# A change to a kernel

A Trainium2 kernel in raw Bass. Each change is traced through the code before it is run; then its result is given, and at the end why.

## The inputs

From the reference program:

~~~python
kernel_name = 'mk_xattn_ffn_d2_seqx_r8_1f18a5'
~~~

The reference program's inputs, by name, type and shape:

~~~text
x: float32 [8, 128, 128]
ctx_768: float32 [8, 128, 96]
L0_xattn_Wq: float32 [128, 128]
L0_xattn_bq: float32 [128]
L0_xattn_Wkv: float32 [256, 96]
L0_xattn_bkv: float32 [256]
L0_xattn_Wo: float32 [128, 128]
L0_xattn_bo: float32 [128]
L0_ffn_router_w: float32 [8, 128]
L0_ffn_expert_fc: float32 [8, 128, 512]
L0_ffn_expert_proj: float32 [8, 128, 512]
L1_xattn_Wq: float32 [128, 128]
L1_xattn_bq: float32 [128]
L1_xattn_Wk: float32 [96, 128]
L1_xattn_bk: float32 [128]
L1_xattn_Wv: float32 [96, 128]
L1_xattn_bv: float32 [128]
L1_xattn_Wo: float32 [128, 128]
L1_xattn_bo: float32 [128]
L1_ffn_Wg: float32 [128, 8]
L1_ffn_bg: float32 [8]
L1_ffn_W1: float32 [8, 128, 256]
L1_ffn_b1: float32 [8, 256]
L1_ffn_W2: float32 [8, 256, 128]
L1_ffn_b2: float32 [8, 128]
~~~

## The kernel

This version passes the check below. Parts that the changes do not touch are left out, as marked.

~~~python
import concourse.bass as bass
from concourse import mybir
from contextlib import ExitStack
import math
B, L, D = 8, 128, 128
M, DC = 128, 96
H, DH = 16, 8
E = 8
F0, F1 = 4 * D, 2 * D
N = B * L
P = 128
C0, C1 = F0 // P, F1 // P
HB = B // 2
# ... lines 14 to 16 left out
SCALE = float(DH) ** -0.5
# ... lines 18 to 23 left out
TRR = 4
FLOOR = 2.0 ** -96
# ... lines 26 to 32 stand in the diff
def columns(sizes):
    at, out = 0, {}
# ... lines 35 to 38 left out
A_AT, A_N = columns(A_COLS)
R_AT, R_N = columns(R_COLS)
def build(nc, x_in, ctx_in, wa_in, wr_in, fc_in, proj_in, w1_in, w2_in, b2_in, out):
# ... lines 42 to 47 left out
    with ctx:
        def sb(name, shape, dt=fp32):
            return ctx.enter_context(nc.sbuf_tensor(name, shape, dt))
        def sem(name):
            return ctx.enter_context(nc.semaphore(name))
        ident = sb("ident", [P, P])
        ones_bf = sb("ones_bf", [P, P], bf16)
        ones = sb("ones", [P, P])
        before = sb("before", [P, P], bf16)
        shift_row = sb("shift_row", [P, 1])
        first_use = sb("first_use", [P, 1])
        bk4 = sb("bk4", [P, 4])
        zero_rows = sb("zero_rows", [H, N // 2])
        minus_half = sb("minus_half", [P, B])
        rank_down = sb("rank_down", [P, E])
        earlier = sb("earlier", [P, E, E, HB])
# ... lines 64 to 67 left out
        ctxT = sb("ctxT", [DC, B * M])
        fc = sb("fc", [P, E, F0])
# ... lines 70 to 73 left out
        def wcol(layer, name):
            if layer == 0 and name in A_AT:
                lo, hi = A_AT[name]
                return wa[:, lo:hi]
            lo, hi = R_AT[name + str(layer) if name in ("wo", "bo") else name]
            return wr[:, lo:hi]
        xr = sb("xr", [P, B, D])
        xn = sb("xn", [P, B, D + 1])
        xT = sb("xT", [P, N])
        q4 = sb("q4", [P, 4, N])
        k4 = sb("k4", [P, 4, N])
# ... lines 85 to 98 left out
        qk_sums = sb("qk_sums", [P, 7])
# ... lines 100 to 112 left out
        base = sb("base", [P, 2, E])
# ... lines 114 to 125 left out
        dense = work[:, 0:2048].rearrange("p (i n) -> p i n", i=4)
# ... lines 127 to 134 left out
        ps = ctx.enter_context(nc.psum_tensor("ps", [P, 8, 512], fp32))
        s_wa, s_wq, s_wr = sem("s_wa"), sem("s_wq"), sem("s_wr")
        s_x = [sem(f"s_x{h}") for h in range(2)]
        s_ctx = [sem(f"s_ctx{h}") for h in range(2)]
        s_fc, s_b2, s_zero = sem("s_fc"), sem("s_b2"), sem("s_zero")
        s_w12 = [sem(f"s_w12_{e}") for e in range(E)]
        scattered = [sem(f"scattered{h}") for h in range(2)]
        pool_const = sem("pool_const")
        dve_const = sem("dve_const")
# ... lines 144 to 150 stand in the diff
        k_ps, k_sb, v_ps, v_sb, q_ps, q_sb = (sem(n) for n in ("k_ps", "k_sb", "v_ps", "v_sb", "q_ps", "q_sb"))
        guard_in, guard_cnt, guard_tot, guard_sb, nan_known, ot_guarded = (
            sem(n) for n in ("guard_in", "guard_cnt", "guard_tot", "guard_sb", "nan_known", "ot_guarded"))
        s_ps, s_top, top_clip, m_ps, m_sb = (sem(n) for n in ("s_ps", "s_top", "top_clip", "m_ps", "m_sb"))
        t_row = [sem(f"t_row{i}") for i in range(TRR)]
        st_ps, p_clamp = sem("st_ps"), sem("p_clamp")
        o_ps, o_sb, t_ps, att_sb, a_ps, ot_sb, y_ps = (
            sem(n) for n in ("o_ps", "o_sb", "t_ps", "att_sb", "a_ps", "ot_sb", "y_ps"))
        lg_ps, oh_rdy, cum_ps, slot_rdy, eid_rdy = (
            sem(n) for n in ("lg_ps", "oh_rdy", "cum_ps", "slot_rdy", "eid_rdy"))
        xsT_ps, xsT_sb, fc_rdy, h_ps, h_relu, h_sq, yt_ps, yt_sb = (
            sem(n) for n in ("xsT_ps", "xsT_sb", "fc_rdy", "h_ps", "h_relu", "h_sq", "yt_ps", "yt_sb"))
        lg1_ps, lg1_sub, lg1_exp, gates_rdy, b2_added = (
            sem(n) for n in ("lg1_ps", "lg1_sub", "lg1_exp", "gates_rdy", "b2_added"))
        up_ps, hT_rdy, dn_ps, x_exp = (sem(n) for n in ("up_ps", "hT_rdy", "dn_ps", "x_exp"))
        s_out = sem("s_out")
        xs_in = [[sem(f"xs_in{h}_{i}") for i in range(len(XS_PARTS))] for h in range(2)]
        b_done = sem("b_done")
        y_out = [[sem(f"y_out{h}_{i}") for i in range(YR)] for h in range(2)]
        tok_rdy, tok_base = sem("tok_rdy"), sem("tok_base")
        gathered = [sem(f"gathered{h}") for h in range(2)]
        CONSTS = 7
# ... lines 173 to 178 left out
        O_DONE.update({16: 5, 18: 6, 20: 7})
        O_T = {2 * b + 8: b for b in range(5)}
# ... lines 181 to 189 stand in the diff
        LN_BANK = [[4, 4], [1, 2], [0, None], [0, 6]]
        LG_BANK = (1, 7)
        B2_STEP = {0: ((0, 0),), 1: ((0, 1),), 2: ((0, 2),), 7: ((0, 3), (0, 4)), 8: ((0, 5), (0, 6)), 9: ((0, 7), (1, 0)),
                   10: ((1, 1), (1, 2)), 11: ((1, 3), (1, 4)), 12: ((1, 5), (1, 6)), 13: ((1, 7),)}
        B2_DONE = lambda idx: sum(len(B2_STEP.get(i, ())) for i in range(idx + 1))
# ... lines 195 to 198 left out
        RING = [{}, {}]
        for layer in range(2):
            for n in range(STEPS):
                m = n - LAG
                if layer == 1 and n == 7:
                    for i in range(4, 8):
                        RING[1]["q", i] = len(RING[1])
                if 0 <= m < 2 * B:
# ... lines 207 to 215 stand in the diff
        ring_no = lambda layer, what: len(RING[0]) * layer + RING[layer][what] + 1
        XT_NO = lambda k, half: 2 * k + half + 1 - (k == 3)
        block = ctx.enter_context(nc.Block())
        @block.sync
        def _(sp):
            sp.dma_start(ctxT[:, 0:512], ctx_in[:, 0:512]).then_inc(s_ctx[0], 16)
            sp.dma_start(wa[:, 0:A_FIRST], wa_in[:, 0:A_FIRST]).then_inc(s_wa, 16)
            sp.dma_start(xr[:, HB:B, :], x_in.rearrange("(b t) d -> t b d", t=L)[:, HB:B, :]).then_inc(s_x[1], 16)
# ... lines 224 to 259 stand in the diff
            sp.wait_ge(zero_rdy, 1)
            sp.dma_start(q4[DH:P:32, :, 0:N // 2], zero_rows[:]).then_inc(q_zeroed, 16)
            def slots_in(h):
                sp.wait_ge(scattered[h], 16 * HB)
                for i, (lo, hi) in enumerate(XS_PARTS):
                    sp.dma_start(xs[:, HT * h + lo:HT * h + hi, :],
                                 slots_x[h].rearrange("(t p) d -> p t d", p=P)[:, lo:hi, :]).then_inc(xs_in[h][i], 16)
            def outputs_in(h):
                for i in range(YR):
                    sp.wait_ge(y_out[h][i], 16 * ((HT + YR - 1 - i) // YR))
                sp.dma_start(yg[:, HB * h:HB * h + HB, :],
                             moe_y[h][0:HB * L, :].rearrange("(b p) d -> p b d", p=P)).then_inc(gathered[h], 16)
# ... lines 272 to 278 stand in the diff
            sp.wait_ge(yt_ps, TILES)
            shift_rows(1)
            expert_weights(E - 1)
            for half in range(2):
                sp.wait_ge(x_exp, E * (half + 1))
                sp.wait_ge(b2_added, E * (half + 1))
                sp.dma_start(out.rearrange("(b t) d -> t b d", t=L)[:, 4 * half:4 * half + 4, :],
                             xr[:, 4 * half:4 * half + 4, :]).then_inc(s_out, 16)
            sp.wait_ge(s_out, 32)
        @block.gpsimd
        def _(pool):
            count = [0]
            def link(ins):
                count[0] += 1
                ins.then_inc(pool_chain, 1)
                pool.wait_ge(pool_chain, count[0])
            nc.gpsimd.memset(ones[:], 1.0).then_inc(ones_rdy, 1)
            pool.wait_ge(ones_rdy, 1)
            nc.gpsimd.affine_select(out=ident[:], in_=ones[:], pattern=[[-1, P]], compare_op=ALU.is_equal,
                                    fill=0.0, base=0, channel_multiplier=1).then_inc(pool_const, 1)
            nc.gpsimd.memset(minus_half[:], -0.5).then_inc(pool_const, 1)
            nc.gpsimd.memset(xs[:, :, 0:D], 0.0).then_inc(pool_const, 1)
            nc.gpsimd.iota(rank_down[:], pattern=[[-1, E]], base=E, channel_multiplier=0,
                           allow_small_or_imprecise_dtypes=True).then_inc(pool_const, 1)
            nc.gpsimd.iota(tile_at[:], pattern=[[P, HT]], base=0, channel_multiplier=0,
                           allow_small_or_imprecise_dtypes=True).then_inc(pool_const, 1)
            nc.gpsimd.iota(full_at[:], pattern=[[P, HB]], base=0, channel_multiplier=0,
                           allow_small_or_imprecise_dtypes=True).then_inc(pool_const, 1)
            nc.gpsimd.iota(xs[:, :, D].rearrange("p (h t) -> p h t", h=2), pattern=[[0, 2], [P, HT]], base=HB * L,
# ... lines 308 to 320 stand in the diff
                nc.gpsimd.tensor_tensor(rstd[:, sl], ve[:, sl], minus_half[:, sl], ALU.pow).then_inc(ln_rstd, 1)
            def add_bo(layer, half):
                pool.wait_ge(s_wr, 16)
                pool.wait_ge(ln_norm, 4 * layer + half + 1)
                sl = slice(4 * half, 4 * half + 4)
                nc.gpsimd.tensor_tensor(xr[:, sl, :], xr[:, sl, :],
# ... lines 327 to 333 stand in the diff
            def scatter(b):
                pool.indirect_dma_start(slots_x[b // HB], bass.IndirectOffsetOnAxis(slot_i[:, b:b + 1], 0),
                                        xn[:, b, :], None).then_inc(scattered[b // HB], 16)
# ... lines 337 to 358 left out
            for j in range(4 * B):
# ... lines 360 to 367 left out
                pool.wait_ge(b_done, ring_no(1, ("st", j)))
# ... lines 369 to 371 left out
        def _(act):
            act.dma_start(xr[:, 0:HB, :], x_in.rearrange("(b t) d -> t b d", t=L)[:, 0:HB, :]).then_inc(s_x[0], 16)
            act.dma_start(wa[:, A_FIRST:A_N], wa_in[:, A_FIRST:A_N]).then_inc(s_wq, 16)
            act.wait_ge(ones_rdy, 1)
            nc.scalar.activation(first_use[:], ones[:, 0:1], ACT.Identity)
            count = [0]
            def link(ins):
                count[0] += 1
                ins.then_inc(act_chain, 1)
                act.wait_ge(act_chain, count[0])
# ... lines 382 to 405 stand in the diff
                act.wait_ge(v_ps, 2 + half + 1)
                src = ps[:, V_BANK[1][half], :].rearrange("p (q g x) -> p q g x", g=4, x=16)
                dst = vaug[:].rearrange("p b (c j g) x -> p (b c) j g x", c=2, j=2)
                for j in range(2):
# ... lines 410 to 429 stand in the diff
            def attention(layer):
                def exp(j):
# ... lines 432 to 434 left out
                    nc.scalar.activation(PT[:, j % PTR, :], ps[:, ring_at(layer, ("st", j)), :], ACT.Exp,
                                         scale=SCALE).then_inc(b_done, 1)
# ... lines 437 to 445 left out
                    nc.scalar.activation(osb[:, b % 2, :], ps[:, 6, 0:256], ACT.Copy).then_inc(o_sb, 1)
                for n in range(STEPS):
# ... lines 448 to 468 stand in the diff
                        guard_evac()
                    if n in O_DONE:
# ... lines 471 to 483 left out
                sl = slice(4 * half, 4 * half + 4)
                nc.scalar.activation(pr[:, sl, :], lg[:, sl, :], ACT.Exp, scale=1.0 / TEMP).then_inc(lg1_exp, 1)
# ... lines 486 to 496 stand in the diff
                if t >= 2:
                    act.wait_ge(h_ps, t - 1)
                nc.scalar.activation(fcb[:, t % 2, :], fc[:, bass.ds(expert, 1), :].rearrange("p a f -> p (a f)"),
                                     ACT.Copy).then_inc(fc_rdy, 1)
            act.wait_ge(eid_rdy, 1)
            act.wait_ge(s_fc, 32)
# ... lines 503 to 521 left out
            for idx in range(2 * E):
                e = idx % E
                act.wait_ge(s_w12[e], 32)
                for c in range(C1):
# ... lines 526 to 528 left out
                    nc.scalar.activation(hT[:, idx % 2, c, :], ps[:, UP_BANK[idx % 2][c], :], ACT.Gelu,
                                         bias=w1[:, e, F1 + c:F1 + c + 1]).then_inc(hT_rdy, 1)
# ... lines 531 to 535 left out
        def _(dve):
            count = [0]
            def link(ins):
                count[0] += 1
                ins.then_inc(dve_chain, 1)
                dve.wait_ge(dve_chain, count[0])
# ... lines 542 to 551 left out
            def ln_normalise(k, half):
                dve.wait_ge(ln_rstd, 2 * k + half + 1)
                if k == 2:
                    dve.wait_ge(scattered[half], 16 * HB)
# ... lines 556 to 561 left out
            def v_evac(half):
                dve.wait_ge(v_ps, half + 1)
                src = ps[:, V_BANK[0][half], :].rearrange("p (q g x) -> p q g x", g=4, x=16)
                dst = vaug[:].rearrange("p b (c j g) x -> p (b c) j g x", c=2, j=2)
# ... lines 566 to 569 left out
            def attention(layer):
# ... lines 571 to 578 left out
                def norm(n, b):
# ... lines 580 to 586 left out
                    nc.vector.tensor_tensor(
# ... lines 588 to 590 left out
                        ALU.mult).then_inc(att_sb, 1)
# ... lines 592 to 595 left out
                    ins = nc.vector.tensor_scalar(OT[:, b, :], ps[:, 7, 256:384], wcol(layer, "bv"), None, ALU.add)
                    ins.then_inc(ot_sb, 1)
                def guarded(half):
                    dve.wait_ge(ot_sb, BB(1, 4 * half + 3))
                    sl = slice(4 * half, 4 * half + 4)
                    nc.vector.copy_predicated(OT[:, sl, :], nan_any[:, 0:1].unsqueeze(2).to_broadcast([P, 4, L]),
                                              vmean[:, sl].unsqueeze(2).to_broadcast([P, 4, L])).then_inc(ot_guarded, 1)
# ... lines 603 to 654 left out
            def guard_count():
                dve.wait_ge(b_done, ring_no(1, ("q", 7)))
                link(nc.vector.tensor_tensor(tn2[:], qk_sums[:], qk_sums[:], ALU.not_equal))
                nc.vector.tensor_reduce(nan_rows[:], tn2[:], axis=AX, op=ALU.add).then_inc(guard_cnt, 1)
            def guard_means():
                dve.wait_ge(guard_sb, 1)
                nc.vector.tensor_scalar(vmean[:], gsb[:, 0:B], 1.0 / M, wcol(1, "bv"), ALU.mult, ALU.add).then_inc(nan_known, 1)
                nc.vector.tensor_scalar(nan_any[:], gsb[:, B:B + 1], 0.5, None, ALU.is_gt).then_inc(nan_known, 1)
                dve.wait_ge(nan_known, 2)
            def tokens(h):
                for i in range(len(XS_PARTS)):
                    dve.wait_ge(xs_in[h][i], 16)
                nc.vector.tensor_copy(tok_i[:, HT * h:HT * h + HT], xs[:, HT * h:HT * h + HT, D]).then_inc(tok_rdy, 1)
# ... lines 668 to 697 left out
            def gate_values(half):
# ... lines 699 to 704 left out
                nc.vector.tensor_tensor(gates[:, sl, :], gates[:, sl, :], gsum[:, sl].unsqueeze(2).to_broadcast([P, 4, E]),
                                        ALU.mult).then_inc(gates_rdy, 1)
# ... lines 707 to 718 left out
            def place_slots(h):
                bs = slice(HB * h, HB * h + HB)
                link(nc.vector.tensor_tensor(oh2[:, bs, :], ps[:, ROUTE, 64:96].rearrange("p (b e) -> p b e", e=E),
                                             base[:, h, :].unsqueeze(1).to_broadcast([P, HB, E]), ALU.add))
                link(nc.vector.tensor_tensor(oh2[:, bs, :], oh2[:, bs, :], oh[:, bs, :], ALU.mult))
                link(nc.vector.tensor_reduce(slot_f[:, bs], oh2[:, bs, :], axis=AX, op=ALU.add))
                nc.vector.tensor_copy(slot_i[:, bs], slot_f[:, bs]).then_inc(slot_rdy, 1)
            def place_experts(h):
                link(nc.vector.tensor_tensor(cmp[:, h], base[:, h, :].unsqueeze(1).to_broadcast([P, HT, E]),
                                             tile_at[:].unsqueeze(2).to_broadcast([P, HT, E]), ALU.is_le))
                ts = slice(HT * h, HT * h + HT)
                link(nc.vector.tensor_reduce(eid_f[:, ts], cmp[:, h], axis=AX, op=ALU.add))
                nc.vector.tensor_scalar(eid[:, ts], eid_f[:, ts], 1.0, None, ALU.subtract).then_inc(eid_rdy, 1)
            def place(h):
                place_bases(h)
# ... lines 734 to 739 stand in the diff
            nc.vector.tensor_scalar(bk4[:], wcol(0, "bk"), shift_row[:, 0:1], None, ALU.subtract).then_inc(dve_const, 1)
# ... lines 741 to 759 left out
            def y_evac(t):
# ... lines 761 to 764 left out
                nc.vector.tensor_copy(ys[:, t % YR, :], ps[:, Y_BANK, 0:D]).then_inc(yt_sb, 1)
            xsT_evac(0)
            for t in range(TILES):
# ... lines 768 to 772 left out
                nc.vector.tensor_tensor(h2[:, t % 2, :], hr[:, t % 2, :], hr[:, t % 2, :], ALU.mult).then_inc(h_sq, 1)
# ... lines 774 to 793 left out
            for idx in range(2 * E):
# ... lines 795 to 801 left out
                for i in range(4):
                    b = 4 * half + i
                    ins = nc.vector.scalar_tensor_tensor(xr[:, b, :], ps[:, DN_BANK[idx % 2], 128 * i:128 * i + 128],
# ... lines 805 to 819 left out
                for h, x in B2_STEP.get(idx, ()):
                    for b in range(4 * h, 4 * h + 4):
                        ins = nc.vector.scalar_tensor_tensor(xr[:, b, :], b2[:, x, :], gates[:, b, x:x + 1], xr[:, b, :],
                                                             ALU.mult, ALU.add)
                    ins.then_inc(b2_added, 1)
                    if (h, x) == B2_STEP[idx][0] and len(B2_STEP[idx]) > 1 and B2_STEP[idx][1][0] == h:
                        dve.wait_ge(b2_added, B2_DONE(idx) - 1)
# ... lines 827 to 835 stand in the diff
                    b = 4 * half + i
                    ins = mm(ps[:, V_BANK[layer][half], 128 * i:128 * i + 128], ctxT[:, M * b:M * b + M],
                             wcol(layer, "wv")[0:DC, :], start=True, stop=True)
                ins.then_inc(v_ps, 1)
            def ln_transpose(k, half):
                pe.wait_ge(ln_norm, 2 * k + half + 1)
# ... lines 842 to 905 stand in the diff
                        pe.wait_ge(s_top, SB(layer, 2 * n - 2))
# ... lines 907 to 913 stand in the diff
                        pe.wait_ge(t_row[b % TRR], 16 * ((BB(layer, b) - 1) // TRR + 1))
                    if ring_no(layer, ("st", 2 * m + 1)) > 3:
                        pe.wait_ge(b_done, ring_no(layer, ("st", 2 * m + 1)) - 3)
                def score(n, i, k):
                    b, u = divmod(n, 2)
                    r = 32 * (2 * u + i)
                    ins = mm(ps[:, S_BANK(layer, 2 * n + i), P * k:P * k + P], q4[r:r + 32, k, L * b:L * b + L],
                             k4[r:r + 32, k, M * b:M * b + M], start=True, stop=True, tile_position=(r, 0))
                    if k == 3:
                        ins.then_inc(s_ps, 1)
                def score_t(m, i, k):
                    b, u = divmod(m, 2)
# ... lines 926 to 930 left out
                def top_transpose(b):
# ... lines 932 to 935 left out
                    if b == 0 and layer == 0:
                        pe.wait_ge(q_sb, 3)
# ... lines 938 to 944 left out
                def values(j):
# ... lines 946 to 948 left out
                    if layer == 0:
                        pe.wait_ge(b_done, ring_no(0, ("st", j)))
# ... lines 951 to 980 left out
                def out_proj(half):
# ... lines 982 to 988 stand in the diff
                        pe.wait_ge(ot_guarded, half + 1)
                    for i in range(4):
                        ins = mm(ps[:, y_bank(layer, half), 128 * i:128 * i + 128], OT[:, 4 * half + i, :], wcol(layer, "wo"),
                                 start=True, stop=True)
                    ins.then_inc(y_ps, 1)
                for n in range(STEPS):
# ... lines 995 to 1019 left out
                    for u in VALUE_UNITS.get(n, ()):
                        values(2 * u)
                        values(2 * u + 1)
                    if layer == 1 and n == 11:
                        pe.wait_ge(guard_in, 1)
                        pe.wait_ge(guard_cnt, 1)
                        mm(ps[:, 6, 256:256 + B], wcol(1, "wv")[0:DC, :], ctxsum[:], start=True, stop=True)
                        mm(ps[:, 6, 256 + B:256 + B + 1], ones[:], nan_rows[:], start=True, stop=True).then_inc(guard_tot, 1)
                    if n in O_T and not grouped(n):
# ... lines 1029 to 1039 stand in the diff
                        ln_transpose(3, 0)
                    if layer == 1 and n == 20:
# ... lines 1042 to 1048 left out
            def gate_scores(half):
                pe.wait_ge(ln_xT, XT_NO(3, half))
# ... lines 1051 to 1054 left out
            def expert_up(idx):
                half, e = divmod(idx, E)
                if idx == 0:
                    pe.wait_ge(b_done, ring_no(1, ("st", 4 * B - 1)))
# ... lines 1059 to 1065 left out
            def expert_down(idx):
# ... lines 1067 to 1072 left out
                for i in range(4):
                    for c in range(C1):
                        ins = mm(ps[:, DN_BANK[idx % 2], P * i:P * i + P], hT[:, idx % 2, c, P * i:P * i + P], w2[:, e, c, :],
                                 start=(c == 0), stop=(c == C1 - 1))
                ins.then_inc(dn_ps, 1)
# ... lines 1078 to 1084 stand in the diff
                    b = HB * h + i
                    ins = mm(ps[:, ROUTE, E * i:E * i + E], xT[:, L * b:L * b + L], wcol(0, "rw"), start=True, stop=True)
                ins.then_inc(lg_ps, 1)
            def ranks(h):
                pe.wait_ge(oh_rdy, h + 1)
                mine = oh[:, HB * h:HB * h + HB, :]
                mm(ps[:, ROUTE, 64:96], before[:], mine.rearrange("p b e -> p (b e)"), start=True, stop=False)
                for b in range(HB - 1):
                    mm(ps[:, ROUTE, 64 + E * (b + 1):96].rearrange("p (b e) -> p b e", e=E), ones_bf[:],
                       mine[:, b:b + 1, :].to_broadcast([P, HB - 1 - b, E]), start=False, stop=(b == HB - 2))
                for b in range(HB):
                    ins = mm(ps[:, ROUTE, 96:104], ones_bf[:], mine[:, b, :], start=(b == 0), stop=(b == HB - 1))
                ins.then_inc(cum_ps, 1)
            pe.wait_ge(ones_rdy, 1)
            for i in range(12):
                mm(ps[:, 7, 0:P], ones[:], ones[:], start=True, stop=True)
# ... lines 1101 to 1114 stand in the diff
            v_proj(1, 1)
            ln_transpose(1, 1)
            def xs_transpose(t):
# ... lines 1118 to 1122 left out
                nc.tensor.transpose(ps[:, XT_BANK, 0:P], xs[:, t, 0:D], ident[:]).then_inc(xsT_ps, 1)
# ... lines 1124 to 1144 left out
            for t in range(TILES):
# ... lines 1146 to 1154 left out
                if t == 1:
                    ranks(1)
# ... lines 1157 to 1163 stand in the diff
            for idx in range(2 * E):
                expert_down(idx)
# ... lines 1166 to 1172 left out
def kernel(**inputs):
# ... lines 1174 to 1176 left out
    def get(name):
        return np.asarray(inputs[name])
    def rows(a):
        out = np.zeros((P, a.shape[1]), a.dtype)
        out[:a.shape[0]] = a
        return out
    def spaced(a):
        out = np.zeros((a.shape[0], 4, 4, 32), a.dtype)
        out[..., 0:DH] = a.reshape(a.shape[0], 4, 4, DH)
        return out.reshape(a.shape[0], 512)
    def groups(a):
        return a.reshape(a.shape[0], 4, 4, DH).transpose(0, 2, 3, 1).reshape(a.shape[0], D)
    def bias4(a):
        out = np.zeros((4, 32, 4), a.dtype)
        out[:, 0:DH, :] = a.reshape(4, 4, DH).transpose(1, 2, 0)
        return out.reshape(P, 4)
    def spread(a):
        return np.broadcast_to(a[None, :], (P, a.shape[0]))
    vperm = np.array([DH * (4 * k + 2 * c + j) + d for c in range(2) for k in range(4) for j in range(2) for d in range(DH)])
    kv = get("L0_xattn_Wkv").reshape(H, 2, DH, DC)
    bkv = get("L0_xattn_bkv").reshape(H, 2, DH)
# ... lines 1198 to 1203 stand in the diff
        wk=groups(rows(get("L1_xattn_Wk"))), wv=rows(get("L1_xattn_Wv")[:, vperm]), wq=groups(get("L1_xattn_Wq")),
        bq=groups(get("L1_xattn_bq")[None]).T,
        wq4=spaced(get("L1_xattn_Wq")), bq4=bias4(get("L1_xattn_bq")),
        bk=groups(get("L1_xattn_bk")[None]).T, bv=get("L1_xattn_bv")[vperm][:, None],
        wo1=get("L1_xattn_Wo")[vperm], bo1=spread(get("L1_xattn_bo")), wg=get("L1_ffn_Wg"), bg=spread(get("L1_ffn_bg")))
    arrays = dict(
        x=get("x").reshape(N, D),
        ctxT=get("ctx_768").reshape(B * M, DC).T,
        wa=np.concatenate([layer0[n] for n in A_COLS], axis=1),
        wr=np.concatenate([rest[n] for n in R_COLS], axis=1),
        fc=get("L0_ffn_expert_fc").transpose(1, 0, 2),
# ... lines 1215 to 1227 left out
~~~

## The check

Each version is built for the chip and then run in the instruction-level simulator with its race detector on. The run must end, and the outputs must be finite and agree with the reference within bounds. A version can fail by a data race, a semaphore race, a deadlock, NaN or inf, wrong values, a read of memory that it has not written, or a refusal by the build. The simulator fills memory that was never written with NaN and refuses most reads of bytes that still belong to an earlier tile.

## Change 1, to the kernel above

~~~diff
--- before.py
+++ after.py
@@ -26,7 +26,7 @@
 FLOOR_SHIFT = -CLAMP + 96 * math.log(2.0) / SCALE
 GATE_EPS = 1e-9
 LN_EPS = 1e-5
-A_COLS = dict(wk=512, wv=128, bk=4, bv=1, bq=4, wq=512)
+A_COLS = dict(wk=512, wv=128, bk=4, bv=1, bq=4, wq=512, wkd=128, bkd=1, wqd=128, bqd=1)
 R_COLS = dict(wo0=128, bo0=128, rw=8, wk=128, wv=128, wq=128, bq=1, wq4=512, bq4=4, bk=1, bv=1, wo1=128, bo1=128,
               wg=8, bg=8)
 A_FIRST = 512 + 128 + 4 + 1
@@ -144,7 +144,8 @@
         ones_rdy, v_clear = sem("ones_rdy"), sem("v_clear")
         zero_rdy, q_zeroed = sem("zero_rdy"), sem("q_zeroed")
         k_in = [sem(f"k_in{h}") for h in range(2)]
-        q_in = [sem(f"q_in{h}") for h in range(2)]
+        q_in = sem("q_in")
+        kb_in, qb_in, k_fill, q_fill = sem("kb_in"), sem("qb_in"), sem("k_fill"), sem("q_fill")
         dve_chain, act_chain, pool_chain = sem("dve_chain"), sem("act_chain"), sem("pool_chain")
         ln_var, ln_rstd, ln_norm, ln_tr, ln_xT = (sem(n) for n in ("ln_var", "ln_rstd", "ln_norm", "ln_tr", "ln_xT"))
         bo_added = sem("bo_added")
@@ -181,9 +182,8 @@
         O_T.update({17: 5, 19: 6, 21: 7})
         A_T = {10: 0, 12: 1, 14: 2, 15: 3, 17: 4, 18: 5, 20: 6, 22: 7}
         grouped = lambda n: n % 2 == 0 and n <= 2 * B
-        Q_STEP = {4: (4,), 5: (5,), 6: (6, 7)}
         FLIP = 2 * (1 - LAG % 2)
-        K_BANK = [[0, 1, 2, 3, 4, 5, 6, 3], [0, 1]]
+        K_BANK = [[0, 1, 2, 3, 4], [0, 1]]
         S_BANK = lambda layer, j: j if layer == 1 and j < 6 else j % 3
         Q_BANK = [[5, 6, 7, 3], [2]]
         V_BANK = [[5, 6], [7, 6]]
@@ -207,9 +207,8 @@
                     RING[layer]["st", 2 * m] = len(RING[layer])
                 if 0 <= m < 2 * B:
                     RING[layer]["st", 2 * m + 1] = len(RING[layer])
-                if layer == 0:
-                    for i in Q_STEP.get(n, ()):
-                        RING[0]["q", i] = len(RING[0])
+                if layer == 0 and n == 4:
+                    RING[0]["q"] = len(RING[0])
                 if layer == 1 and n == 6:
                     RING[1]["ln"] = len(RING[1])
         ring_at = lambda layer, what: 3 + RING[layer][what] % 3
@@ -224,36 +223,42 @@
             sp.dma_start(ctxT[:, 512:1024], ctx_in[:, 512:1024]).then_inc(s_ctx[1], 16)
             sp.dma_start(wr[:], wr_in).then_inc(s_wr, 16)
             sp.dma_start(proj[:], proj_in).then_inc(s_fc, 16)
-            sp.wait_ge(pool_const, CONSTS)
-            sp.wait_ge(tok_base, 1)
-            for h in range(2):
+            def zero_slots(h):
+                sp.wait_ge(pool_const, CONSTS)
+                sp.wait_ge(tok_base, 1)
                 sp.dma_start(slots_x[h].rearrange("(t p) d -> p t d", p=P),
                              xs[:, HT * h:HT * h + HT, :]).then_inc(s_zero, 16)
-            sp.dma_start(fc[:], fc_in).then_inc(s_fc, 16)
             def shift_rows(layer):
                 for b in range(B):
                     sp.wait_ge(m_sb, BB(layer, b))
                     sp.dma_start(q4[DH:P:32, :, L * b:L * b + L], mT[:, b % TRR, :]).then_inc(t_row[b % TRR], 16)
                     if layer == 1 and b >= 1:
                         expert_weights(b - 1)
+                    if layer == 0 and b == 1:
+                        sp.wait_ge(q_fill, 1)
+                        sp.wait_ge(b_done, ring_no(0, "q"))
+                        spread(q4, 3, 1, qb_in)
+                        sp.dma_start(fc[:], fc_in).then_inc(s_fc, 16)
+                    if layer == 0 and b in (3, 4):
+                        zero_slots(b - 3)
             def expert_weights(e):
                 sp.dma_start(w1[:, e, :], w1_in[:, e, :]).then_inc(s_w12[e], 16)
                 sp.dma_start(w2[:, e], w2_in[:, e]).then_inc(s_w12[e], 16)
             def keys_in(h):
-                sp.wait_ge(k_sb, 8 + h + 1)
+                sp.wait_ge(k_sb, 5 + h + 1)
                 if h == 1:
                     sp.wait_ge(st_ps, 4 * B)
                 spread(k4, h, h, k_in[h])
-            def queries_in(h):
-                if h == 0:
-                    sp.wait_ge(q_sb, 5)
-                else:
-                    sp.wait_ge(b_done, ring_no(1, ("q", 1)))
-                spread(q4, 2 + h, h, q_in[h], 4 - 2 * h)
-            def spread(dst, i, h, landed, groups=4):
-                for g in range(groups):
+            def queries_in():
+                sp.wait_ge(q_sb, 5)
+                spread(q4, 2, 0, q_in)
+            def spread(dst, i, h, landed):
+                for g in range(4):
                     sp.dma_start(dst[32 * g:32 * g + DH, :, 512 * h:512 * h + 512],
                                  dense[32 * g:32 * g + 32, i, :]).then_inc(landed, 16)
+            sp.wait_ge(k_fill, 1)
+            sp.wait_ge(k_sb, 5)
+            spread(k4, 1, 1, kb_in)
             shift_rows(0)
             keys_in(0)
             keys_in(1)
@@ -272,7 +277,7 @@
             slots_in(0)
             slots_in(1)
             outputs_in(0)
-            queries_in(0)
+            queries_in()
             outputs_in(1)
             sp.dma_start(b2[:], b2_in).then_inc(s_b2, 16)
             sp.wait_ge(fc_rdy, TILES)
@@ -308,13 +313,6 @@
                            channel_multiplier=1, allow_small_or_imprecise_dtypes=True).then_inc(tok_base, 1)
             nc.gpsimd.iota(xn[:, :, D].rearrange("p (h b) -> p h b", h=2), pattern=[[0, 2], [L, HB]], base=0,
                            channel_multiplier=1, allow_small_or_imprecise_dtypes=True)
-            link(nc.gpsimd.memset(earlier[:], float(P)))
-            nc.gpsimd.affine_select(out=earlier[:], in_=earlier[:], pattern=[[1, E], [-1, E], [0, HB]],
-                                    compare_op=ALU.is_gt, fill=0.0, base=0, channel_multiplier=0).then_inc(pool_const, 1)
-            link(nc.gpsimd.memset(ones_bf[:], 1.0))
-            link(nc.gpsimd.affine_select(out=before[:], in_=ones_bf[:], pattern=[[1, P]], compare_op=ALU.is_gt,
-                                         fill=0.0, base=0, channel_multiplier=-1))
-            nc.gpsimd.memset(zero_rows[:], 0.0).then_inc(zero_rdy, 1)
             def rsqrt(k, half):
                 pool.wait_ge(ln_var, 2 * k + half + 1)
                 sl = slice(4 * half, 4 * half + 4)
@@ -327,7 +325,15 @@
                                         wcol(layer, "bo").unsqueeze(1).to_broadcast([P, 4, D]),
                                         ALU.add).then_inc(bo_added, 1)
             rsqrt(0, 0)
+            link(nc.gpsimd.memset(earlier[:], float(P)))
+            nc.gpsimd.affine_select(out=earlier[:], in_=earlier[:], pattern=[[1, E], [-1, E], [0, HB]],
+                                    compare_op=ALU.is_gt, fill=0.0, base=0, channel_multiplier=0).then_inc(pool_const, 1)
+            link(nc.gpsimd.memset(ones_bf[:], 1.0))
+            link(nc.gpsimd.affine_select(out=before[:], in_=ones_bf[:], pattern=[[1, P]], compare_op=ALU.is_gt,
+                                         fill=0.0, base=0, channel_multiplier=-1))
             rsqrt(0, 1)
+            nc.gpsimd.memset(q4[:, :, 512:1024], 0.0).then_inc(q_fill, 1)
+            nc.gpsimd.memset(zero_rows[:], 0.0).then_inc(zero_rdy, 1)
             add_bo(0, 0)
             add_bo(0, 1)
             rsqrt(1, 0)
@@ -382,24 +388,31 @@
             def ln_evac(k, half):
                 act.wait_ge(ln_tr, 2 * k + half + 1)
                 if k == 1 and half == 0:
-                    act.wait_ge(q_ps, 8)
+                    act.wait_ge(q_ps, 5)
                 if k == 2:
                     act.wait_ge(lg_ps, half + 1)
                 if k == 3 and half == 0:
-                    act.wait_ge(q_ps, 13)
+                    act.wait_ge(q_ps, 10)
                 nc.scalar.activation(xT[:, 512 * half:512 * half + 512], ps[:, LN_BANK[k][half], :],
                                      ACT.Copy).then_inc(ln_xT, 1)
             def ln_evac_ring():
                 act.wait_ge(ln_tr, 6)
                 act.wait_ge(lg_ps, 2)
                 nc.scalar.activation(xT[:, 512:1024], ps[:, ring_at(1, "ln"), :], ACT.Copy).then_inc(b_done, 1)
-            def keys_evac(layer, i):
-                act.wait_ge(k_ps, 8 * layer + i + 1)
-                half, k = divmod(i, 4)
-                nc.scalar.activation(k4[:, k, 512 * half:512 * half + 512], ps[:, K_BANK[layer][i], :], ACT.Identity,
-                                     bias=bk4[:, k:k + 1]).then_inc(k_sb, 1)
+            def keys_evac(i):
+                act.wait_ge(k_ps, i + 1)
+                nc.scalar.activation(k4[:, i, 0:512], ps[:, K_BANK[0][i], :], ACT.Identity,
+                                     bias=bk4[:, i:i + 1]).then_inc(k_sb, 1)
+            def second_keys_evac():
+                act.wait_ge(k_ps, 5)
+                nc.scalar.activation(dense[:, 1, :], ps[:, K_BANK[0][4], :], ACT.Identity,
+                                     bias=wcol(0, "bkd")).then_inc(k_sb, 1)
+            def second_queries_evac():
+                act.wait_ge(q_ps, 5)
+                nc.scalar.activation(dense[:, 3, :], ps[:, ring_at(0, "q"), :], ACT.Identity,
+                                     bias=wcol(0, "bqd")).then_inc(b_done, 1)
             def dense_keys_evac(half):
-                act.wait_ge(k_ps, 8 + half + 1)
+                act.wait_ge(k_ps, 5 + half + 1)
                 nc.scalar.activation(dense[:, half, :], ps[:, K_BANK[1][half], :], ACT.Identity, bias=wcol(1, "bk"),
                                      accum_out=qk_sums[:, half:half + 1]).then_inc(k_sb, 1)
             def values_evac(half):
@@ -410,20 +423,19 @@
                     ins = nc.scalar.activation(dst[:, 8 * half:8 * half + 8, j, :, 8 * j:8 * j + 8],
                                                src[:, :, :, 8 * j:8 * j + 8], ACT.Copy)
                 ins.then_inc(v_sb, 1)
-            def queries_evac(layer, i):
-                act.wait_ge(q_ps, 8 * layer + i + 1)
-                half, k = divmod(i, 4)
-                nc.scalar.activation(q4[:, k, 512 * half:512 * half + 512], ps[:, Q_BANK[layer][i], :], ACT.Identity,
-                                     bias=wcol(layer, "bq")[:, k:k + 1]).then_inc(q_sb, 1)
+            def queries_evac(i):
+                act.wait_ge(q_ps, i + 1)
+                nc.scalar.activation(q4[:, i, 0:512], ps[:, Q_BANK[0][i], :], ACT.Identity,
+                                     bias=wcol(0, "bq")[:, i:i + 1]).then_inc(q_sb, 1)
             def dense_queries_evac():
-                act.wait_ge(q_ps, 9)
+                act.wait_ge(q_ps, 6)
                 nc.scalar.activation(dense[:, 2, :], ps[:, Q_BANK[1][0], :], ACT.Identity, bias=wcol(1, "bq"),
                                      accum_out=qk_sums[:, 2:3]).then_inc(q_sb, 1)
-            def queries_evac_ring(layer, i):
-                act.wait_ge(q_ps, 5 * layer + i + 1)
-                nc.scalar.activation(q4[:, i % 4, 512:1024], ps[:, ring_at(layer, ("q", i)), :], ACT.Identity,
-                                     bias=wcol(layer, "bq4" if layer else "bq")[:, i % 4:i % 4 + 1],
-                                     accum_out=qk_sums[:, i - 1:i] if layer else None).then_inc(b_done, 1)
+            def queries_evac_ring(i):
+                act.wait_ge(q_ps, i + 3)
+                nc.scalar.activation(q4[:, i - 4, 512:1024], ps[:, ring_at(1, ("q", i)), :], ACT.Identity,
+                                     bias=wcol(1, "bq4")[:, i - 4:i - 3],
+                                     accum_out=qk_sums[:, i - 1:i]).then_inc(b_done, 1)
             def guard_evac():
                 act.wait_ge(guard_tot, 1)
                 nc.scalar.activation(gsb[:], ps[:, 6, 256:256 + B + 1], ACT.Copy).then_inc(guard_sb, 1)
@@ -448,21 +460,19 @@
                     m = n - LAG
                     if layer == 1 and n == 7:
                         for i in range(4, 8):
-                            queries_evac_ring(1, i)
+                            queries_evac_ring(i)
                     if 0 <= m < 2 * B:
                         exp(2 * m)
                     if n % 2 == 0 and 2 <= n <= 2 * B:
                         top_evac(n // 2 - 1)
                     if 0 <= m < 2 * B:
                         exp(2 * m + 1)
-                    if layer == 0 and n < 2:
-                        keys_evac(0, 4 + 2 * n)
-                        keys_evac(0, 5 + 2 * n)
+                    if layer == 0 and n == 0:
+                        second_keys_evac()
                     if layer == 0 and n == 2:
                         ln_evac(0, 1)
-                    if layer == 0:
-                        for i in Q_STEP.get(n, ()):
-                            queries_evac_ring(0, i)
+                    if layer == 0 and n == 4:
+                        second_queries_evac()
                     if layer == 1 and n == 6:
                         ln_evac_ring()
                     if layer == 1 and n == 11:
@@ -486,11 +496,11 @@
             act.wait_ge(s_wa, 16)
             act.wait_ge(dve_const, 1)
             for i in range(3):
-                keys_evac(0, i)
+                keys_evac(i)
             ln_evac(0, 0)
-            keys_evac(0, 3)
+            keys_evac(3)
             for i in range(4):
-                queries_evac(0, i)
+                queries_evac(i)
             attention(0)
             def fc_copy(t):
                 expert = act.value_load(eid[0:1, t:t + 1], min_val=0, max_val=E - 1)
@@ -734,6 +744,9 @@
                 place_slots(h)
             dve.wait_ge(pool_const, 1)
             link(nc.vector.tensor_reduce(shift_row[:], ident[:, DH:P:32], axis=AX, op=ALU.add))
+            nc.vector.tensor_scalar(k4[:, :, 512:1024].rearrange("p a (r n) -> p a r n", n=P),
+                                    ones[:].unsqueeze(1).unsqueeze(1).to_broadcast([P, 4, 4, P]), shift_row[:, 0:1], -1.0,
+                                    ALU.mult, ALU.mult).then_inc(k_fill, 1)
             dve.wait_ge(s_x[0], 16)
             ln_stats(0, 0)
             dve.wait_ge(s_wa, 16)
@@ -827,9 +840,11 @@
         @block.tensor
         def _(pe):
             mm = nc.tensor.matmul
-            def k_proj(layer, i):
-                half, k = divmod(i, 4) if layer == 0 else (i, 0)
-                mm(ps[:, K_BANK[layer][i], :], wcol(layer, "wk")[0:DC, P * k:P * k + P],
+            def k_proj(i):
+                mm(ps[:, K_BANK[0][i], :], wcol(0, "wk")[0:DC, P * i:P * i + P], ctxT[:, 0:512],
+                   start=True, stop=True).then_inc(k_ps, 1)
+            def dense_keys(layer, half):
+                mm(ps[:, K_BANK[0][4] if layer == 0 else K_BANK[1][half], :], wcol(layer, "wk" if layer else "wkd")[0:DC, :],
                    ctxT[:, 512 * half:512 * half + 512], start=True, stop=True).then_inc(k_ps, 1)
             def v_proj(layer, half):
                 for i in range(4):
@@ -842,64 +857,58 @@
                 for i in range(4):
                     ins = nc.tensor.transpose(ps[:, LN_BANK[k][half], 128 * i:128 * i + 128], xn[:, 4 * half + i, 0:D], ident[:])
                 ins.then_inc(ln_tr, 1)
-            def q_proj(layer, i):
-                half, k = divmod(i, 4) if layer == 0 else (i, 0)
-                if k == 0:
-                    pe.wait_ge(ln_xT, 4 * layer + half + 1)
-                mm(ps[:, Q_BANK[layer][i], :], wcol(layer, "wq")[:, P * k:P * k + P], xT[:, 512 * half:512 * half + 512],
+            def q_proj(i):
+                if i == 0:
+                    pe.wait_ge(ln_xT, 1)
+                mm(ps[:, Q_BANK[0][i], :], wcol(0, "wq")[:, P * i:P * i + P], xT[:, 0:512],
                    start=True, stop=True).then_inc(q_ps, 1)
+            def dense_queries():
+                pe.wait_ge(ln_xT, 5)
+                mm(ps[:, Q_BANK[1][0], :], wcol(1, "wq"), xT[:, 0:512], start=True, stop=True).then_inc(q_ps, 1)
             def second_half(layer, n):
                 if layer == 0 and n == 0:
                     pe.wait_ge(ln_xT, 1)
                     pe.wait_ge(s_ctx[1], 16)
-                    k_proj(0, 4)
-                    pe.wait_ge(q_sb, 1)
-                    k_proj(0, 5)
-                if layer == 0 and n == 1:
-                    pe.wait_ge(q_sb, 2)
-                    k_proj(0, 6)
-                    pe.wait_ge(q_sb, 4)
-                    k_proj(0, 7)
+                    dense_keys(0, 1)
                 if layer == 0 and n == 2:
                     pe.wait_ge(k_sb, 5)
                     ln_transpose(0, 1)
-                    pe.wait_ge(k_sb, 6)
+                    pe.wait_ge(q_sb, 1)
                     v_proj(0, 0)
                 if layer == 0 and n == 3:
-                    pe.wait_ge(k_sb, 7)
+                    pe.wait_ge(q_sb, 2)
                     v_proj(0, 1)
-                if layer == 0:
-                    for i in Q_STEP.get(n, ()):
-                        query(0, i)
+                if layer == 0 and n == 4:
+                    pe.wait_ge(b_done, ring_no(0, "q") - 3)
+                    mm(ps[:, ring_at(0, "q"), :], wcol(0, "wqd"), xT[:, 512:1024], start=True, stop=True).then_inc(q_ps, 1)
                 if layer == 1 and n == 6:
                     pe.wait_ge(b_done, ring_no(1, "ln") - 3)
                     pe.wait_ge(ln_norm, 6)
                     for i in range(4):
                         ins = nc.tensor.transpose(ps[:, ring_at(1, "ln"), 128 * i:128 * i + 128], xn[:, 4 + i, 0:D], ident[:])
                     ins.then_inc(ln_tr, 1)
-            def query(layer, i):
-                pe.wait_ge(b_done, ring_no(layer, ("q", i)) - 3)
-                mm(ps[:, ring_at(layer, ("q", i)), :], wcol(layer, "wq4" if layer else "wq")[:, P * (i - 4):P * (i - 4) + P], xT[:, 512:1024],
-                   start=True, stop=True).then_inc(q_ps, 1)
             def second_queries():
                 pe.wait_ge(b_done, ring_no(1, "ln"))
                 for i in range(4, 8):
-                    query(1, i)
+                    pe.wait_ge(b_done, ring_no(1, ("q", i)) - 3)
+                    mm(ps[:, ring_at(1, ("q", i)), :], wcol(1, "wq4")[:, P * (i - 4):P * (i - 4) + P], xT[:, 512:1024],
+                       start=True, stop=True).then_inc(q_ps, 1)
             def attention(layer):
                 def scores(n):
                     b, u = divmod(n, 2)
-                    if u == 0 and b % 4 == 0:
-                        if layer == 1:
-                            pe.wait_ge(k_in[b // 4], 64)
-                            pe.wait_ge(q_zeroed, 16)
-                        else:
-                            pe.wait_ge(k_sb, b + 4)
-                        if b == 4:
-                            pe.wait_ge(b_done, ring_no(layer, ("q", 7)))
-                        elif layer == 1:
-                            pe.wait_ge(q_in[0], 64)
-                        else:
-                            pe.wait_ge(q_sb, 4)
+                    if layer == 0 and n == 0:
+                        pe.wait_ge(k_sb, 4)
+                        pe.wait_ge(q_sb, 4)
+                    if layer == 0 and n == 8:
+                        pe.wait_ge(kb_in, 64)
+                        pe.wait_ge(qb_in, 64)
+                    if layer == 1 and n == 0:
+                        pe.wait_ge(k_in[0], 64)
+                        pe.wait_ge(q_zeroed, 16)
+                        pe.wait_ge(q_in, 64)
+                    if layer == 1 and n == 8:
+                        pe.wait_ge(k_in[1], 64)
+                        pe.wait_ge(b_done, ring_no(1, ("q", 7)))
                     if layer == 1 and n == 3:
                         pe.wait_ge(s_top, SB(layer, 1))
                     elif n >= (4 if layer else 1):
@@ -907,7 +916,7 @@
                 def scores_t(m):
                     b, u = divmod(m, 2)
                     if m == 0 and layer == 0:
-                        pe.wait_ge(k_sb, 8)
+                        pe.wait_ge(k_sb, 5)
                         pe.wait_ge(ln_xT, 2)
                         pe.wait_ge(v_sb, 1)
                     if u == 0:
@@ -982,7 +991,7 @@
                     pe.wait_ge(s_wr, 16)
                     pe.wait_ge(s_top, SB(layer, 4 * B - 3 + half))
                     if layer == 0 and half == 1:
-                        pe.wait_ge(k_sb, 10)
+                        pe.wait_ge(k_sb, 7)
                     if layer == 0:
                         pe.wait_ge(ot_sb, BB(0, 4 * half + 3))
                     else:
@@ -1029,11 +1038,11 @@
                         o_transpose(n, O_T[n])
                     if layer == 0 and n == 16:
                         pe.wait_ge(s_top, SB(0, 4 * B - 1))
-                        k_proj(1, 0)
+                        dense_keys(1, 0)
                     if layer == 0 and n == 17:
                         ln_transpose(1, 0)
                     if layer == 0 and n == 18:
-                        k_proj(1, 1)
+                        dense_keys(1, 1)
                         ranks(0)
                     if layer == 1 and n == 18:
                         pe.wait_ge(s_top, SB(1, 4 * B - 2))
@@ -1078,7 +1087,7 @@
             def router(h):
                 pe.wait_ge(ln_xT, 3 + h)
                 if h == 0:
-                    pe.wait_ge(k_sb, 9)
+                    pe.wait_ge(k_sb, 6)
                 if h == 1:
                     pe.wait_ge(eid_rdy, 1)
                 for i in range(HB):
@@ -1101,14 +1110,14 @@
             pe.wait_ge(s_ctx[0], 16)
             pe.wait_ge(s_wa, 16)
             for i in range(4):
-                k_proj(0, i)
+                k_proj(i)
             pe.wait_ge(pool_const, 1)
             ln_transpose(0, 0)
             pe.wait_ge(s_wq, 16)
             for i in range(3):
-                q_proj(0, i)
+                q_proj(i)
             pe.wait_ge(k_sb, 4)
-            q_proj(0, 3)
+            q_proj(3)
             attention(0)
             pe.wait_ge(slot_rdy, 1)
             v_proj(1, 0)
@@ -1157,7 +1166,7 @@
                 if t == 17:
                     ln_transpose(2, 0)
                 if t == 18:
-                    q_proj(1, 0)
+                    dense_queries()
             down(TILES - 1)
             pe.wait_ge(yt_sb, TILES)
             attention(1)
@@ -1198,6 +1207,8 @@
     layer0 = dict(
         wk=spaced(rows(kv[:, 0].reshape(D, DC).T)), wv=rows(kv[:, 1].reshape(D, DC)[vperm].T),
         wq=spaced(get("L0_xattn_Wq").T), bq=bias4(get("L0_xattn_bq")),
+        wkd=groups(rows(kv[:, 0].reshape(D, DC).T)), bkd=groups(bkv[:, 0].reshape(1, D)).T,
+        wqd=groups(get("L0_xattn_Wq").T), bqd=groups(get("L0_xattn_bq")[None]).T,
         bk=bias4(bkv[:, 0].reshape(D)), bv=bkv[:, 1].reshape(D)[vperm][:, None])
     rest = dict(
         wo0=get("L0_xattn_Wo").T[vperm], bo0=spread(get("L0_xattn_bo")), rw=get("L0_ffn_router_w").T,
~~~

### Trace

**Step 1, inventory.**
- A_COLS: four new columns sets wkd, bkd, wqd, bqd in `wa` (258 fp32, 1032 B per partition).
- Semaphores: `q_in` becomes one; `kb_in`, `qb_in`, `k_fill`, `q_fill` are new.
- Tables: Q_STEP goes, K_BANK[0] shrinks to banks 0 to 4, RING[0] holds one "q" instead of four.
- sync: slot zeroing and the `fc` load move into `shift_rows(0)`; spreads of `dense` slots 1 and 3 into `k4` and `q4` are added; wait numbers change.
- gpsimd: `earlier`, `ones_bf`, `before`, `zero_rows` move past `rsqrt(0, 0)`; a memset of `q4[:, :, 512:1024]` is added.
- scalar: dense evacuations replace four key and four query evacuations; k_ps and q_ps numbers change.
- vector: a fill of `k4[:, :, 512:1024]`.
- tensor: `dense_keys`, `dense_queries`, new waits in `second_half`, `scores`, `scores_t`, `router`, `out_proj`.
- host: four new arrays.

**Step 2, host layout.** Does the dense layout match the spread? `groups` sends column (k, j, d) to 32j+4d+k. The DMA source `dense[32 * g:32 * g + 32, i, :]` is 32 rows of 512, and the destination is 8 rows by 4 by 512; row 4d+k lands at partition 32g+d, block k. That is where `spaced` puts (k, g, d). `wkd` is [128,128], `bkd` and `bqd` are [128,1], `wqd` uses the same transpose as `wq`. All widths match A_COLS.

**Step 3, load of the new columns.** A_FIRST is still 645, so all four lie in the `s_wq` load. PE executes `pe.wait_ge(s_wq, 16)` before the q projections, hence before `dense_keys(0, 1)`. ACT reads `bkd` only after `act.wait_ge(k_ps, 5)`, which follows PE's wait. Both reads are ordered.

**Step 4, padding rows of k4.** The old evacuation wrote all 128 partitions, with -1 in row 32g+8 from `bk4` and zeros elsewhere. The new fill is ones × shift_row × -1. `shift_row` sums `ident[:, DH:P:32]`, so it is 1 at rows 8, 40, 72, 104. The fill gives -1 there and -0.0 elsewhere, the same values. `shift_row` is linked, so the Trainium skill's warning on a stale per-partition statistic is met; `ones` precedes `pool_const` 1. One pointer scalar, one immediate and three free dims are an ordinary form. SP waits `k_fill` before the spread, and PE waits `kb_in` 64 at n=8, so the fill reaches PE in order. ACT writes only columns 0:512.

**Step 5, padding rows of q4.** Pool zeros columns 512:1024, then SP waits `q_fill` inside b=1. Could `shift_rows` for b=4 land before the zeroing? SP passes b=1 first, so no. The spread touches rows 32g to 32g+7 and the shift row is 32g+8: disjoint. PE at n=8 waits `qb_in` 64, issued after `q_fill`. Ordered.

**Step 6, counts.**
- k_ps: 4+1=5 in layer 0, then 6 and 7; `dense_keys_evac` waits 6, 7.
- k_sb: 5, then 6 and 7; `keys_in` waits 6, 7; router 6; out_proj 7.
- q_ps: 4+1=5, dense layer 1 is 6, ring i=4..7 is 7..10; `i + 3` gives 7..10; `ln_evac(3, 0)` waits 10.
- q_sb: 4 in layer 0, 5 with the layer-1 dense one; `queries_in` waits 5.

Every number is reachable.

**Step 7, ring.** Score entries number 4B=32, plus one "q" makes 33; before, 32+4=36. Both are multiples of three, so the layer change keeps its bank rotation. "q" is placed after both "st" of n=4, and ACT executes `second_queries_evac` after `exp(2 * m + 1)`: the orders agree. PE waits `ring_no(0, "q") - 3`, the last ring user of that bank, if there is one. LAG's value is not printed; the first old query held this same ring position at n=4.

**Step 8, banks at the start.**
- Bank 4: `ln_transpose(0, 0)`, evacuated (`ln_xT` 1), then `dense_keys(0, 1)`, then `ln_transpose(0, 1)` after k_sb 5. Ring use of 4 waits `ln_xT` 2.
- Bank 5: q 0, then `v_proj(0, 0)` after q_sb 1; ring use after `v_sb` 1.
- Bank 6: q 1, then `v_proj(0, 1)` after q_sb 2.
- Bank 3: k 3, then q 3 after k_sb 4; `scores(0)` waits q_sb 4 before any ring write.
- Bank 7: q 2, guarded by `pe.wait_ge(q_sb, 3)`.
- Banks 0 to 2: scores wait k_sb 4.

No two engines meet in one bank.

**Step 9, deadlock.** SP now blocks on k_sb 5 before any shift row. That needs PE n=0 and ACT n=0, neither of which needs a shift row. At b=1, SP blocks on the "q" evacuation. What does ACT need first? Exps with m up to 4−LAG. If LAG were 2, m=2 (b=1) would precede q, but on SP the b=1 shift DMA stands before the wait for q, so that wait would not close a cycle. `m_sb` for b=1 comes from scores n=2, 3. At n=8 PE waits `kb_in` and `qb_in`, both already issuable. At b=3 and 4, SP waits `pool_const` 7, and the seventh increment needs only `ln_var` 1. No cycle appears.

**Step 10, xT for the second queries.** The matmul at n=4 reads `xT[:, 512:1024]` without a wait of its own. `scores_t` at m=0 has `pe.wait_ge(ln_xT, 2)`; that precedes it if LAG is at most 4 and scores_t comes first. The PE step order is in left-out lines; the removed `query(0, 4)` stood in the same function at the same n with the same kind of wait, so the order it relied on is not altered. `ln_evac(1, 0)` overwrites `xT` after q_ps 5.

**Step 11, reuse of dense.** Slot 1 is rewritten by `dense_keys_evac(1)` after PE n=18, which follows PE's `kb_in` wait at n=8. Slot 3 is read by `qb_in`, also awaited at n=8. The open point is what else shares `work` in layer 0; lines 114 to 125 are left out. No printed line writes `work` then.

**Step 12, moved blocks.** `before` and `ones_bf` are linked ahead of `rsqrt(0, 1)`, whose `ln_rstd` reaches PE through `ln_norm`, so `ranks` is ordered. `earlier` still raises `pool_const`. `fc` is still covered by `act.wait_ge(s_fc, 32)`. Slot zeroing precedes `slots_in` on SP; the scatter's wait on `s_zero` is left out, but the total is still 32. `zero_rows` is guarded by `zero_rdy`. `keys_in(1)` waits `st_ps` 4B before overwriting the columns filled by `kb_in`.

**Step 13, space and names.** Growth is 1032 B and three semaphores; the SBUF total cannot be formed. The local `spread` on sync is defined before its first call, and its dropped `groups` argument has no printed caller left.

**Step 14, forecast.** No printed line yields a fault. The riskiest access is PE's n=8 read of `k4` and `q4`, whose bytes now come from a fill plus four DMAs; `pe.wait_ge(kb_in, 64)` and `pe.wait_ge(qb_in, 64)`, behind SP's waits on `k_fill` and `q_fill`, close it. What remains is the unseen sharing of `work`, which would be a race or wrong values. The version is expected to pass.

Verdict before the run: it passes the check (chance of passing: 79 in 100).

### Result

The version failed with a data race.

~~~text
RaceCondition: Single-core race (core 0)
READ(minus_half) without proper synchronization with prior op WRITE(minus_half) which is Pool instruction #8, but this READ is only synchronized with Pool instructions through #7.
Prior Instruction I-180 :  PL Memset out=[dt.float32@minus_half_set:[[8, 128], [1, 8]]] mode=Const constant=3204448256  update:S[pool_const]++1
Current Instruction I-188 :  PL TensorTensor wait:S[ln_var]>=1 out=[dt.float32@rstd_set:[[8, 128], [1, 4]]] in=[dt.float32@ve_set:[[8, 128], [1, 4]], dt.float32@minus_half_set:[[8, 128], [1, 4]]] op=AluOpType.pow  update:S[ln_rstd]++1
~~~

## Trying a fix

The message pairs I-180, the Pool `memset(minus_half[:], -0.5)`, with I-188, the `tensor_tensor` in `rsqrt(0, 0)`. The read waits only `ln_var` 1. DVE raises that after `dve.wait_ge(pool_const, 1)`, which counts just the `affine_select` into `ident`, so Pool's work is known complete through #7, while the memset is #8 and raises `pool_const` to 2. Before the change, `link(nc.gpsimd.memset(earlier[:], float(P)))` and its successors stood in front of `rsqrt(0, 0)`; their waits on `pool_chain` also covered the memset. Moving them behind the call set the race off. A repair must supply a wait on Pool between memset and read. Six increments of `pool_const` precede the call and the seventh follows it, so a wait for 6 keeps the move and leaves no earlier increment uncounted. `rsqrt(0, 1)` already follows links.

~~~diff
--- before.py
+++ after.py
@@ -325,4 +325,5 @@
                                         wcol(layer, "bo").unsqueeze(1).to_broadcast([P, 4, D]),
                                         ALU.add).then_inc(bo_added, 1)
+            pool.wait_ge(pool_const, 6)
             rsqrt(0, 0)
             link(nc.gpsimd.memset(earlier[:], float(P)))
~~~

The wait orders the completed write of `minus_half` before its first read, and later reads on Pool inherit it. The six increments, from `ident` through `full_at`, all stand ahead of the wait and need nothing behind it, so no deadlock arises; a wait for 7 would deadlock. No space or semaphore is added. The remaining risk is a later fault that this early race hid, above all sharing of `work` with `dense` slots 1 and 3. Chance of passing: 80 in 100.

The patched version passed the check.

The pass confirms the missing order and, for the check, the patch cures the fault; it was not run on a chip. It orders more than needed: count 2 already reaches `minus_half`, so `rsqrt(0, 0)` also waits for four later Pool instructions that it does not need. "A repair must supply a wait on Pool" is false: raising `dve.wait_ge(pool_const, 1)` before `ln_stats(0, 0)` to 2 would also order the read, through `ln_var`. The body of `ln_stats`, where `ln_var` is raised, is left out; the message's wait on `ln_var` and its "through #7" agree with this path.

## Why change 1 failed

The deciding rule comes from the message: program order on Pool does not count as synchronisation, so a Pool reader needs an explicit drain of Pool after the write, or an order, direct or through another engine, that reaches the completion of the write, by its own increment or by that of a later Pool compute instruction. Before the change three `link` calls, each with `pool.wait_ge(pool_chain, count[0])`, gave that order.

The Trainium skill's GPSIMD page warns of partitions that a different core wrote. Here write and read of `minus_half` both cover 128 partitions, so each core reads its own writes.

On a chip. Only the checker objects to this; by the code and the pages no harm to the result on a chip follows (not run).

The trace in hindsight. Step 12 went wrong. It checked the moved blocks only for their later users: "`before` and `ones_bf` are linked ahead of `rsqrt(0, 1)`" and "`earlier` still raises `pool_const`". It never asked what the instruction now in front, `rsqrt(0, 0)`, lost when the three links left.

Listing the operands of that call shows `minus_half`, whose memset has no link, and counting the increments of `pool_const` shows that the remaining wait stops one short.

Step 9 even noted that the seventh `pool_const` increment "needs only `ln_var` 1", so the new position was seen without asking what `rsqrt(0, 0)` reads. Step 14's "No printed line yields a fault" was therefore false: the memset, the read and the short wait on `pool_const` are all printed. It ranked the `k4` and `q4` reads as riskiest; with one wait added for `minus_half`, the patched version passed with those reads unchanged. The other counts recheck: 258 columns, 1032 bytes, 33 ring entries and three more semaphores.

To carry over. When a block of linked Pool instructions moves behind another Pool instruction, list the operands that this instruction reads from earlier unlinked Pool writes, and count whether its remaining waits reach those writes.
